# A change to a kernel

A Trainium2 kernel in raw Bass. Each change is traced through the code before it is run; then its result is given, and at the end why.

## The inputs

From the reference program:

~~~python
kernel_name = 'mk_cond_resid_d4_seqx_r2_ed1a04'
~~~

The reference program's inputs, by name, type and shape:

~~~text
x: float32 [2, 2048, 512]
itok_B_0_2: int32 [2]
condB_zX: float32 [2]
condB_zY: float32 [2]
condB_zR: float32 [2]
itok_B_0_6: int32 [2]
condB_tauraws: float32 [2]
cond_256: float32 [2, 128]
condB_bn2: float32 [2]
cond_1024: float32 [2, 512]
L0_cond_W1: float32 [512, 128]
L0_cond_b1: float32 [128]
L0_cond_v: float32 [128]
L2_cond_down_w: float32 [8, 512, 128]
L2_cond_down_b: float32 [8, 128]
L2_cond_up_w: float32 [8, 128, 512]
L2_cond_up_b: float32 [8, 512]
L2_cond_ln_g: float32 [8, 512]
L2_cond_ln_b: float32 [8, 512]
L3_cond_tau_ctx: float32 []
L3_cond_Wg: float32 [512, 1024]
L3_cond_bg: float32 [512]
L3_cond_Wn1: float32 [128, 512]
L3_cond_bn1: float32 [128]
L3_cond_Wsoma: float32 [512, 512]
L3_cond_bsoma: float32 [512]
L3_cond_Wtemp: float32 [512, 512]
L3_cond_btemp: float32 [512]
L3_cond_Wout: float32 [512, 512]
L3_cond_gamma: float32 [512]
L3_cond_beta: float32 [512]
~~~

## The kernel

This version passes the check below. Parts that the changes do not touch are left out, as marked.

~~~python
import math
from contextlib import ExitStack
import concourse.bass as bass
from concourse import mybir
F32 = mybir.dt.float32
F32R = mybir.dt.float32r
I32 = mybir.dt.int32
ALU = mybir.AluOpType
ACT = mybir.ActivationFunctionType
AX = mybir.AxisListType
P = 128
B, T, E = 2, 2048, 512
# ... lines 13 to 16 left out
GN = GT * P
NG = NT // GT
GROUPS = B * NG
LAST = GROUPS - 1
# ... lines 21 to 27 left out
def build_program(nc, x, xT, ptype, zx, zy, zr, profile, tau_raws, wn2, bn2, blend, w1, b1, v,
# ... lines 29 to 31 left out
    with ctx:
        def sb(name, shape, dt=F32, stack=ctx):
            return stack.enter_context(nc.sbuf_tensor(name, shape, dt))
        def sem(name):
            return ctx.enter_context(nc.semaphore(name))
# ... lines 37 to 66 left out
        xr = sb("xr", [P, 2, GT, E])
# ... lines 68 to 98 left out
        with s2:
            def sb2(name, shape, dt=F32):
                return sb(name, shape, dt, s2)
            x2b0 = sb2("x2b0", [P, GT, E])
# ... lines 103 to 111 left out
            wo_h = sb2("wo_h", [P, KE, E], F32R)
            wo_st, wo_l = staged("wo_l", [P, KE, E], s2)
            th = sb2("th", [P, KE, GN], F32R)
            tl = sb2("tl", [P, KE, GN], F32R)
            x2b1 = sb2("x2b1", [P, GT, E])
            xh = sb2("xh", [P, KE, GN], F32R)
            xl = sb2("xl", [P, KE, GN], F32R)
            hb1 = sb2("hb1", [P, GN])
            wn2_rep = sb2("wn2_rep", [P, 2, P])
        z = nar
        x3f = soma
        y_t = tr[:].rearrange("p i d n -> p (i d) n")
        hb = (hb0, hb1)
        junk = hb0[:]
        pairs = ((xh, xl), (th, tl))
        def x3_pair(g):
            return pairs[g % 2]
        def x2_of(q):
            return xr[:, q] if q < 2 else (x2b0, x2b1)[q % 2][:]
        def trace_pair(g):
            return pairs[(g + 1) % 2]
        def product_pair(g):
# ... lines 134 to 140 stand in the diff
        up_mm = sem("up_mm")
        y_add = sem("y_add")
        ln_nmu = sem("ln_nmu")
        ln_ss = sem("ln_ss")
        ln_p = sem("ln_p")
        ln_rs = sem("ln_rs")
        ln_w = sem("ln_w")
        x3_done = sem("x3_done")
        x3T_mm = sem("x3T_mm")
        x3T_hi = sem("x3T_hi")
        x3T_lo = sem("x3T_lo")
        n1_mm = sem("n1_mm")
        n1_act = sem("n1_act")
        mod_mm = sem("mod_mm")
        mod_sig = sem("mod_sig")
        mod_half = sem("mod_half")
        pre_mm = sem("pre_mm")
        ctx_mm = sem("ctx_mm")
        ctx_scan = sem("ctx_scan")
        pre_add = sem("pre_add")
# ... lines 161 to 199 left out
        with s1:
# ... lines 201 to 206 left out
            xts = sb1("xts", [P, 3, KE, GN])
# ... lines 208 to 226 left out
            zin = sb1("zin", [P, B, NT])
            zout = sb1("zout", [P, B, NT])
            rnorm = sb1("rnorm", [P, B, NT])
            typ_i = sb1("typ_i", [P, B], I32)
            typ = sb1("typ", [P, B])
            sel = sb1("sel", [P, 3, B])
            coef = sb1("coef", [P, 5, B])
            cnt = sb1("cnt", [P, B, NT])
            ZX, ZY, NEG_ZR, MID = 0, 1, 3, 4
            tmask = uw[:, 1, 0:B * P].rearrange("p (b l) -> p b l", b=B)
            bmask = dw[:, 1].rearrange("p k a -> p (k a)").rearrange("p (b c d) -> p b c d", b=B, c=NT)
            early = xr[:, 1].rearrange("p g e -> p (g e)")
            hidden_m = early[:, 0:384].rearrange("p (m l) -> p m l", m=3)
            hidden_b = early[:, 384:1152].rearrange("p (m c d) -> p m c d", m=3, c=NT)
            counts = early[:, 1152:1200].rearrange("p (m c) -> p m c", m=3)
            row_bu, row_s, row_beta = ln_g_row[:, 0], ln_g_row[:, 1], gamma_row[:]
            as_slot = lambda t: t.rearrange("p (k u) l -> p k (u l)", k=KE)
            as_tiles = lambda t: t.rearrange("p k (u l) -> p (k u) l", u=1)
            xt_slot = [[xts[:, 0], xts[:, 1], xts[:, 2], as_slot(probT[:])],
# ... lines 246 to 252 stand in the diff
            G4, REP = (5, 0), (7, 0)
            TURNED = ((3, 4, 1, 2), (1, 2, 1, 2))
            POOLED = lambda b, c: (3, 4, 0, 6)[c % 4] if b else (3, 4, 7)[c % 3]
            ids_in = sem("ids_in")
            coef_in = sem("coef_in")
            rows_in = sem("rows_in")
            rows_set = sem("rows_set")
            x_in = [[sem(f"x_in{b}{j}") for j in range(NG)] for b in range(B)]
# ... lines 261 to 269 stand in the diff
            w_lo = sem("w_lo")
            pool_const = sem("pool_const")
            masks_set = sem("masks_set")
            params_set = sem("params_set")
            setup_a = sem("setup_a")
            w1_in = sem("w1_in")
            v_set = sem("v_set")
            hid_mm = sem("hid_mm")
            hid_act = sem("hid_act")
            score_mm = sem("score_mm")
            wlog_set = sem("wlog_set")
            score_use = sem("score_use")
            stat = sem("stat")
            wcol_act = sem("wcol_act")
            wsel_act = sem("wsel_act")
            zsum_mm = sem("zsum_mm")
            blog_set = sem("blog_set")
            bexp_act = sem("bexp_act")
            bx_lo = sem("bx_lo")
            prob_sub = sem("prob_sub")
# ... lines 290 to 308 left out
            with nc.Block() as block:
                def x1_of(n):
                    return xb[:, n // NG, part(n % NG)]
                def beside_rows(b, j, shift):
                    at = GN * j + 1 + shift
                    return beside_dram[b:b + 1, at:at + GN].rearrange("o (c p) e -> p (o c) e", p=P)
                def local_rows(n):
                    b, j = n // NG, n % NG
                    return local_dram[b:b + 1, GN * j:GN * j + GN].rearrange("o (c p) e -> p (o c) e", p=P)
                def beside_landed(eng, b, j):
                    if 0 <= j < NG:
                        eng.wait_ge(beside_out[b][j], 32 if j in (0, NG - 1) else 16)
                @block.sync
                def _(sp):
                    def load_xt(b, j):
                        xT_b = xT[b:b + 1].rearrange("o (k p) t -> p (o k) t", p=P)
                        sp.dma_start(xt_slot[b][j], xT_b[:, :, GN * j:GN * j + GN]).then_inc(xt_in[b][j], 16)
                    def load_x(b, j):
                        x_b = x[b:b + 1].rearrange("o (c p) e -> p (o c) e", p=P)
                        sp.dma_start(xb[:, b, part(j)], x_b[:, part(j)]).then_inc(x_in[b][j], 16)
                    def store_beside(n):
                        b, j = n // NG, n % NG
                        sp.wait_ge(beside_done, n + 1)
                        done = beside_out[b][j]
                        sp.dma_start(beside_rows(b, j, 0), x1_of(n)).then_inc(done, 16)
                        if j == 0:
                            sp.dma_start(beside_dram[b:b + 1, 0], xb[1:2, b, 0]).then_inc(done, 16)
                        elif j == NG - 1:
                            sp.dma_start(beside_dram[b:b + 1, T + 1], xb[P - 2:P - 1, b, NT - 1]).then_inc(done, 16)
                    def store_local(n):
                        sp.wait_ge(local_done, n + 1)
# ... lines 340 to 346 stand in the diff
                            sp.wait_ge(beside_done, GROUPS)
# ... lines 348 to 354 stand in the diff
                        sp.dma_start(b1_sb[:], col(b1)).then_inc(w1_in, 16)
                        sp.dma_start(v_sb[:], col(v)).then_inc(w1_in, 16)
                        for dst, src in ((typ_i[:], ptype), (coef[:, 0], zx), (coef[:, 1], zy),
                                         (coef[:, 2], zr)):
                            sp.dma_start(dst, row(src, P)).then_inc(coef_in, 16)
                        sp.dma_start(ids[:], profile.rearrange("(o n) -> o n", o=1)).then_inc(ids_in, 16)
                        for j in range(1, NG):
                            load_xt(0, j)
                        for j in range(NG):
                            load_x(0, j)
                        sp.wait_ge(ids_in, 16)
                        sp.wait_ge(pool_const, 8)
                        for b in range(B):
                            pid = sp.value_load(ids[0:1, b:b + 1], min_val=0, max_val=7)
                            one = bass.ds(pid, 1)
                            sp.dma_start(db_cols[:, b:b + 1], down_b[one, :].rearrange("o p -> p o"))\
                              .then_inc(cols_in, 16)
                            at = slice(2 * Q * b, 2 * Q * b + 1)
                            sp.dma_start(row_bu[at], up_b[one, :]).then_inc(rows_in, 16)
                            sp.dma_start(row_s[at], ln_b[one, :]).then_inc(rows_in, 16)
# ... lines 375 to 381 left out
                        for j in range(NG):
                            load_xt(1, j)
                        for j in range(NG):
                            load_x(1, j)
                        sp.dma_start(wn1_st[:], chunks(wn1)).then_inc(w_in[2], 16)
                    sp.wait_ge(rows_set, S_ROWS)
                    for b in range(B):
                        for i, t in enumerate((row_bu, row_s)):
                            sp.dma_start(rows_dram[b:b + 1, i], t[2 * Q * b:2 * Q * b + 1]).then_inc(rows_out, 16)
                    store_beside(0)
                    sp.wait_ge(rows_out, 16 * 2 * B)
                    sp.dma_start(gamma_row[:], row(gamma, P)).then_inc(rows2_in, 16)
                    for b in range(B):
                        pid = sp.value_load(ids[0:1, b:b + 1], min_val=0, max_val=7)
                        sp.dma_start(ln_g_row[:, b], ln_g[bass.ds(pid, 1), :].broadcast_to([P, E]))\
                          .then_inc(rows2_in, 16)
                    store_beside(1)
                    sp.wait_ge(hid_mm, 2 * NG)
                    sp.dma_start(wg_st[:, 0:KE], chunks(wg)[:, 0:KE]).then_inc(w_in[0], 16)
                    store_beside(2)
# ... lines 402 to 408 stand in the diff
                    store_beside(5)
                    store_local(5)
                    beside_landed(sp, 1, 0)
                    beside_landed(sp, 1, 1)
                    sp.dma_start(ws_st[:], chunks(wsoma)).then_inc(w2_in[0], 16)
                    store_beside(6)
                    store_local(6)
                    sp.wait_ge(pool_mm, B * NT)
                    sp.dma_start(wo_st[:], chunks(wout)).then_inc(w2_in[2], 16)
                    store_beside(7)
                    store_local(7)
                    beside_landed(sp, 1, 2)
                    beside_landed(sp, 1, 3)
                    sp.dma_start(wt_st[:], chunks(wtemp)).then_inc(w2_in[1], 16)
# ... lines 423 to 428 stand in the diff
                            load_x2(g + 3)
                        sp.wait_ge(o_done, GT * g + GT)
                        sp.dma_start(out_v[:, g:g + 1].rearrange("p u c e -> p (u c) e"), xr[:, g % 2])\
                          .then_inc(o_out, 16)
                    for c in range(GT):
                        sp.wait_ge(o_done, GT * LAST + c + 1)
                        sp.dma_start(out_v[:, LAST:LAST + 1, c].rearrange("p u e -> p (u e)"),
                                     xr[:, LAST % 2, c]).then_inc(o_out, 16)
                    sp.wait_ge(o_out, 16 * (GROUPS - 1 + GT))
                @block.gpsimd
                def _(po):
                    n = [0]
                    def step(ins):
                        n[0] += 1
                        ins.then_inc(pool_const, 1)
                    def settle():
                        po.wait_ge(pool_const, n[0])
                    diag = dict(compare_op=ALU.not_equal, fill=1.0)
                    step(po.memset(ln_g_row[:].rearrange("p b e -> p (b e)"), 0.0))
                    step(po.memset(ident[:], 0.0))
# ... lines 449 to 477 left out
                    for r in range(P // Q):
                        quad = slice(Q * r, Q * r + Q)
                        step(po.affine_select(out=rep[quad, 0:3], in_=rep[quad, 0:3], base=0, pattern=[[0, 3], [-1, NT]],
                                              channel_multiplier=1, **diag))
                    assert n[0] == POOL_N, n[0]
                    flat = lambda t: t.rearrange("p g e -> p (g e)")
                    def channels(n):
                        xg = x1_of(n)
                        po.wait_ge(x1_done, GT * (n + 1))
                        if n:
                            po.wait_ge(local_done, n)
                        po.tensor_tensor(side[:, :, 1:E - 1], xg[:, :, 0:E - 2], xg[:, :, 2:E], ALU.add)\
                          .then_inc(chan, 1)
                        po.tensor_scalar(side[:, :, 0:1], xg[:, :, 1:2], 2.0, None, ALU.mult).then_inc(chan, 1)
                        po.tensor_scalar(side[:, :, E - 1:E], xg[:, :, E - 2:E - 1], 2.0, None, ALU.mult)\
                          .then_inc(chan, 1)
                    def add_up_bias(q):
                        if q == 0:
                            po.wait_ge(rows_out, 16 * 2 * B)
# ... lines 497 to 515 stand in the diff
                    def weight2_low(n, hi, lo, stage):
                        po.wait_ge(w2_hi, n)
                        po.tensor_tensor(lo, stage, f32(hi), ALU.subtract).then_inc(w2_lo, 1)
                    def add_row(q, i, to, done):
                        b = q // NG
                        po.dma_start(to, rows_dram[b:b + 1, i].rearrange("(p c) e -> p c e", p=1)
                                     .broadcast_to([P, GT, E]), accum_op=ALU.add).then_inc(done, 16)
                    def add_shift(q):
                        po.wait_ge(x3T_mm, KE * q + KE)
                        add_row(q, 1, xr[:, q % 2], shift_add[q % 2])
                    def rstd(ready, ss, eps, rs, n, chain, done, c):
                        po.wait_ge(ready, n + 1)
                        po.tensor_tensor(rs[:, c:c + 1], ss[:, c:c + 1], eps, ALU.add).then_inc(chain, 1)
                        po.wait_ge(chain, n + 1)
                        po.tensor_tensor(rs[:, c:c + 1], rs[:, c:c + 1], NEG_HALF, ALU.pow).then_inc(done, 1)
                    channels(0)
                    add_up_bias(0)
                    channels(1)
                    add_before(0)
                    add_up_bias(1)
                    add_after(0)
                    channels(2)
                    weight_low(0, wn1_h[:], wn1_l[:], wn1_st[:])
                    add_before(1)
                    channels(3)
                    add_after(1)
                    weight_low(1, wg_h[:, 0:KE], wg_l[:, 0:KE], wg_st[:, 0:KE])
                    channels(4)
                    for c in range(GT):
                        rstd(ln_ss, ss_a, EPSILON, rs_a, c, ln_p, ln_rs, c)
# ... lines 546 to 567 stand in the diff
                            rstd(o_ss, ss_o, EPSILON_4, rs_o, GT * g + c, o_p, o_rs, c)
                @block.scalar
                def _(act):
                    def load(dst, src):
                        act.dma_start(dst, src).then_inc(params_in, 16)
                        n_params[0] += 16
                    with nc.allow_non_contiguous_dma(reason="small parameters"):
                        load(taus[:, 0:1], row(tau_ctx, P))
                        load(taus[:, 1:3], row(tau_raws, P))
                        load(wn2_col[:], wn2.rearrange("d p -> p d"))
                        load(bias_n2[:], row(bn2, P))
                        for d in range(2):
                            load(blend_sb[:, d], col(blend[d]))
                        load(bias_g[:], col(bg))
                        load(bias_soma[:], col(bsoma))
                        load(bias_temp[:], col(btemp))
                        load(bias_n1[:], col(bn1))
                    assert n_params[0] == N_PARAMS
                    def tanh(b, j):
                        n = NG * b + j
# ... lines 588 to 612 left out
                            act.wait_ge(prob_sub, NG * b + j + 1)
                            act.activation(prob[:, part(j)], prob[:, part(j)], ACT.Exp).then_inc(prob_act, 1)
                    def sums_raw(b):
                        act.wait_ge(g4_mm, NG * (b + 1))
                        act.activation(g_raw[:], bank[G4[b]][:], ACT.Copy).then_inc(g_cp, 1)
                    def sums_hi(b):
                        act.wait_ge(rep_mm, b + 1)
                        act.activation(g_hl[:, b], bank[REP[b]][:], ACT.Copy).then_inc(g_hi, 1)
                    def bw_evict(b, j):
                        act.wait_ge(bxT_mm, NG * b + j + 1)
                        if b > 0:
                            act.wait_ge(pool_mm, NT * (b - 1) + GT * (j + 1))
                        act.activation(bw_hl[0:64, part(j)].rearrange("k c t -> k (c t)"),
                                       bank[TURNED[b][j]][0:64], ACT.Copy).then_inc(bw_cp, 1)
                    def probT_evict(b, j):
                        act.wait_ge(probT_mm, NG * b + j + 1)
                        act.activation(probT[:, part(j)].rearrange("p c l -> p (c l)"), bank[TURNED[b][j]][:],
                                       ACT.Copy).then_inc(probT_cp, 1)
                    def mix_local(n):
                        b = n // NG
# ... lines 633 to 640 stand in the diff
                        b = n // NG
                        act.wait_ge(mix_v, n + 1)
                        act.wait_ge(chan, 3 * (n + 1))
                        act.activation(x1_of(n), x1_of(n), ACT.Identity, scale=coef[:, ZY, b:b + 1])\
                           .then_inc(beside_done, 1)
                    def x2_evict(q):
                        if q == 0:
                            beside_landed(act, 0, 1)
                        for k in ks:
                            act.wait_ge(x2T_mm, KE * q + k + 1)
                            act.activation(wide[:, k], bank[X2T(q)[k]][:], ACT.Identity,
                                           bias=up_cols[:, q // NG, k:k + 1]).then_inc(x2T_ev, 1)
                    def relu(q):
                        act.wait_ge(down_mm, q + 1)
                        act.activation(z[:], bank[DOWN(q)][:], ACT.Relu, bias=db_cols[:, q // NG:q // NG + 1])\
                           .then_inc(z_act, 1)
                    def ln_moments(q, c):
                        n = GT * q + c + 1
                        act.wait_ge(y_add, n)
                        act.activation(nmu_a[:, c:c + 1], sum_a[:, c:c + 1], ACT.Copy, scale=-1.0 / E)\
# ... lines 661 to 679 left out
                            n = 2 * g + d + 1
                            act.wait_ge(mod_mm, n)
                            act.activation(mod[:, d], bank[MOD[d]][:], ACT.Tanh, bias=bias_n2[:, d:d + 1], scale=0.5)\
                               .then_inc(mod_sig, 1)
                            act.wait_ge(mod_sig, n)
                            act.activation(mod[:, d], mod[:, d], ACT.Identity, bias=ONE, scale=0.5)\
                               .then_inc(mod_half, 1)
                    def keep_ctx(g, k):
                        act.wait_ge(ctx_scan, KE * g + k + 1)
                        act.activation(carry[:, k, 0:1], hb[k % 2][:, GN - 1:GN], ACT.Copy).then_inc(ctx_kept, 1)
                    def sigmoid_gate(g, k):
                        act.wait_ge(pre_add, KE * g + k + 1)
                        act.activation(wgb[:, k % 2], wgb[:, k % 2], ACT.Tanh, bias=bias_g[:, k:k + 1],
                                       scale=0.5)\
                           .then_inc(wg_act, 1)
                    def keep_traces(g, k):
                        act.wait_ge(tr_scan, 2 * (KE * g + k + 1))
                        act.activation(carry[:, k, 1:3], tr[:, k % 2, :, GN - 1], ACT.Copy).then_inc(carried, 1)
                    def trace_hi(g, k):
                        act.wait_ge(blended, KE * g + k + 1)
# ... lines 700 to 706 stand in the diff
                        act.wait_ge(gated, KE * g + k + 1)
                        act.activation(soma[:, k], bank[SOMA[k]][:], ACT.Gelu,
                                       bias=bias_soma[:, k:k + 1]).then_inc(soma_act, 1)
                    def gate(g, k):
                        act.wait_ge(temp_mm, KE * g + k + 1)
                        act.activation(wide[:, k], bank[TEMP[k]][:], ACT.Tanh,
                                       bias=bias_temp[:, k:k + 1], scale=0.5).then_inc(gate_act, 1)
                    def product_hi(g, k):
                        act.wait_ge(prod, KE * g + k + 1)
                        act.activation(product_pair(g)[0][:, k], wide[:, k], ACT.Copy).then_inc(prod_hi, 1)
                    def out_moments(g, c):
                        n = GT * g + c + 1
                        act.wait_ge(out_mm, n)
                        act.activation(hb1[:], bank[OUT[c]][:], ACT.Identity, accum_out=sum_o[:, c:c + 1])\
                           .then_inc(o_sum, 1)
                        act.wait_ge(o_sum, n)
                        act.activation(nmu_o[:, c:c + 1], sum_o[:, c:c + 1], ACT.Copy, scale=-1.0 / E)\
                           .then_inc(o_nmu, 1)
                        act.wait_ge(o_nmu, n)
                        act.activation(junk, bank[OUT[c]][:], ACT.Square, bias=nmu_o[:, c:c + 1],
# ... lines 727 to 793 left out
                    beside_landed(act, 0, 3)
# ... lines 795 to 801 left out
                    for g in range(GROUPS):
# ... lines 803 to 812 left out
                        if g == 0:
                            weight_hi(2, wo_h[:], wo_st[:])
# ... lines 815 to 846 left out
                def _(pe):
                    def hidden(b, j):
# ... lines 849 to 852 left out
                        elif b == 1 and j == 0:
                            pe.wait_ge(hid_act, NG)
                        elif b == 1 and j == 1:
                            pe.wait_ge(g_cp, 1)
                        elif b == 1:
# ... lines 858 to 862 left out
                    def scores(b, j):
# ... lines 864 to 867 left out
                        elif b == 1 and j < 2:
                            pe.wait_ge(probT_cp, 3 + j)
                        elif b == 1:
# ... lines 871 to 913 left out
                    def prob_transposes(b, j):
# ... lines 915 to 917 left out
                        elif j < 2:
# ... lines 919 to 925 left out
                    def pooled(b, c):
# ... lines 927 to 934 left out
                        elif n == 1:
                            pe.wait_ge(probT_cp, 2)
                        elif b == 0 and c >= 3:
                            pe.wait_ge(x1_done, n - 2)
                        elif b and c < 2:
                            pe.wait_ge(x1_done, NT)
                        elif b and c == 2:
                            pe.wait_ge(g_lo, B)
                        elif b and c == 3:
                            pe.wait_ge(norm, B)
                        elif b:
                            pe.wait_ge(x1_done, n - 3)
                        acc = bank[POOLED(b, c)][:]
                        pe.matmul(acc, probT[:, c], xb[:, b, c], start=True, stop=False)
                        pe.matmul(acc, bw_hl[:, c], g_hl[:, b], start=False, stop=True).then_inc(pool_mm, 1)
                    def split3(acc, wh, wl, xh_, xl_, start, stop):
                        pe.matmul(acc, wl, xh_, start=start, stop=False)
                        pe.matmul(acc, wh, xl_, start=False, stop=False)
                        return pe.matmul(acc, wh, xh_, start=False, stop=stop)
                    def by_x3(g, acc, w_h, w_l, off, cols):
                        xh, xl = x3_pair(g)
                        for i in ks:
                            ins = split3(acc, w_h[:, off + i, cols], w_l[:, off + i, cols], xh[:, i], xl[:, i],
                                         i == 0, i == KE - 1)
                        return ins
                    def chunk(k):
# ... lines 961 to 967 stand in the diff
                        for k in ks:
                            if q == 0 and k >= 2:
                                pe.wait_ge(x2T_ev, k - 1)
                            if g >= 0 and k == 0:
                                pe.wait_ge(mod_sig, 2 * g + 2)
                            if g >= 0 and k == 2:
                                pe.wait_ge(pre_add, KE * g + 2)
                            if g >= 0 and k == 3:
                                pe.wait_ge(ctx_scan, KE * g + 2)
                            for c in range(GT):
                                last = pe.transpose(bank[X2T(q)[k]][:, chunk(c)], x2_of(q)[:, c, chunk(k)], ident[:])
                            last.then_inc(x2T_mm, 1)
                    def down(q):
                        b = q // NG
                        pe.wait_ge(lw_in[b], 32)
                        pe.wait_ge(x2T_ev, KE * q + 3)
                        for k in ks:
                            if k == KE - 1:
                                pe.wait_ge(x2T_ev, KE * q + KE)
# ... lines 987 to 1003 left out
                    def x3_transposes(q):
                        pe.wait_ge(x3_done, GT * q + GT)
                        for k in ks:
                            if q == 0 and k >= 2:
                                pe.wait_ge(x3T_hi, k - 1)
                            for c in range(GT):
                                last = pe.transpose(bank[X3T(q)[k]][:, chunk(c)], xr[:, q % 2, c, chunk(k)], ident[:])
                            last.then_inc(x3T_mm, 1)
                    def front(g):
# ... lines 1013 to 1022 left out
                        for k in ks:
                            if k == 0:
                                pe.wait_ge(x3T_hi, KE * g + 3)
                            elif k == 1:
                                pe.wait_ge(n1_act, g + 1)
                            elif k == 2:
# ... lines 1029 to 1034 left out
                            elif k == 1 and g > 0:
                                pe.wait_ge(o_done, GT * g)
                            elif k == 3:
# ... lines 1038 to 1048 left out
                    def soma_in(g, k, adapted):
# ... lines 1050 to 1053 left out
                        elif k == 1:
                            pe.wait_ge(ctx_scan, KE * g + 3)
                        elif k == 2 and adapted:
                            pe.wait_ge(x2T_ev, KE * (g + 1) + 1)
                        elif k == 2:
                            pe.wait_ge(mod_sig, 2 * g + 2)
                        elif adapted:
# ... lines 1061 to 1077 left out
                    def output(g):
                        ph, pl = product_pair(g)
                        for c in range(GT):
                            for i in ks:
                                if c == 0:
                                    pe.wait_ge(prod_lo, KE * g + i + 1)
                                last = split3(bank[OUT[c]][:], ph[:, i, chunk(c)], pl[:, i, chunk(c)],
                                              wo_h[:, i], wo_l[:, i], i == 0, i == KE - 1)
# ... lines 1086 to 1149 left out
                    for g in range(GROUPS):
# ... lines 1151 to 1167 left out
                def _(ve):
# ... lines 1169 to 1190 left out
                    mask(ve.tensor_tensor(coef[:, MID], coef[:, ZX], coef[:, ZY], ALU.add))
                    settle()
                    mask(ve.tensor_scalar(coef[:, MID], coef[:, MID], -2.0, 1.0, ALU.mult, ALU.add))
                    settle()
                    mask(ve.tensor_tensor(coef[:, MID], coef[:, MID], coef[:, 2], ALU.add))
# ... lines 1196 to 1198 left out
                    mask(ve.tensor_tensor(sel[:, 2], sel[:, 0], sel[:, 1], ALU.add))
                    settle()
                    mask(ve.tensor_scalar(sel[:, 2], sel[:, 2], -1.0, 1.0, ALU.mult, ALU.add))
                    settle()
                    ve.wait_ge(pool_const, POOL_N)
                    for b in range(B):
# ... lines 1205 to 1209 left out
                        for m in (1, 2):
                            for dst, src in kinds:
                                mask(ve.scalar_tensor_tensor(dst, src(m), sel[:, m, b:b + 1], dst,
                                                             ALU.mult, ALU.add))
# ... lines 1214 to 1219 left out
                    def read_scores(b, j):
# ... lines 1221 to 1228 left out
                        ve.tensor_tensor(prob[:, part(j)], acc, tmask[:, one].broadcast_to([P, GT, P]),
                                         ALU.add).then_inc(score_use, 1)
                        ve.wait_ge(score_use, k + 1)
                        link(ve.tensor_reduce(imax[:, b, part(j)], prob[:, part(j)], AX.X, ALU.max), False)
                    def softmax_in(b):
# ... lines 1234 to 1236 left out
                        link(ve.tensor_tensor(blog[:], bmask[:, b], bmax[:, one].broadcast_to([P, NT, NT]), ALU.add))
# ... lines 1238 to 1252 left out
                    def normalise_out(b):
# ... lines 1254 to 1258 left out
                        link(ve.tensor_reduce(zout[:, b], bexp[:], AX.X, ALU.add), False)
                    def normalise(b):
                        ve.wait_ge(prob_act, NG * (b + 1))
                        link(ve.tensor_reduce(zin[:, b], prob[:], AX.X, ALU.add))
                        link(ve.tensor_tensor(zin[:, b], zin[:, b], zout[:, b], ALU.add))
# ... lines 1264 to 1269 left out
                    def x1(b, c):
                        n = NT * b + c
                        ve.wait_ge(pool_mm, n + 1)
                        ve.scalar_tensor_tensor(xb[:, b, c], bank[POOLED(b, c)][:], rnorm[:, b, c:c + 1],
                                                xb[:, b, c], ALU.mult, ALU.add).then_inc(x1_done, 1)
# ... lines 1275 to 1278 left out
                    def stencil(n):
# ... lines 1280 to 1283 left out
                        ve.scalar_tensor_tensor(s, flat(side), coef[:, ZX, b:b + 1], s, ALU.mult, ALU.add)\
                          .then_inc(local_done, 1)
                    def rows():
# ... lines 1287 to 1289 left out
                        made(ve.tensor_tensor(row_s, row_s, row_beta, ALU.add))
# ... lines 1291 to 1301 left out
                    def params_alpha():
                        ve.wait_ge(setup_a, 1)
                        param(ve.tensor_scalar(alpha[:], alpha[:], 1.0, None, ALU.add))
                        param(ve.reciprocal(alpha[:], alpha[:]), False)
                    def params_blend():
                        ve.wait_ge(setup_a, 2)
                        param(ve.tensor_tensor(blend_t[:, 2], blend_w[:, 0], blend_w[:, 1], ALU.add))
# ... lines 1309 to 1316 left out
                    def y_sum(q, c):
                        ve.wait_ge(up_mm, GT * q + c + 1)
                        if q == 0 and c == 0:
                            beside_landed(ve, 0, 2)
                        ve.scalar_tensor_tensor(y_t[:, c], bank[UP(q)[c]][:], 1.0, x2_of(q)[:, c],
                                                ALU.mult, ALU.add, accum_out=sum_a[:, c:c + 1]).then_inc(y_add, 1)
                    def ln_weigh(q, c):
# ... lines 1324 to 1326 left out
                        ve.scalar_tensor_tensor(y_t[:, c], y_t[:, c], nmu_a[:, c:c + 1], ln_g_row[:, q // NG],
                                                ALU.add, ALU.mult).then_inc(ln_w, 1)
                    def ln_apply(q, c):
# ... lines 1330 to 1333 left out
                        ve.scalar_tensor_tensor(xr[:, q % 2, c], y_t[:, c], rs_a[:, c:c + 1], x2_of(q)[:, c],
                                                ALU.mult, ALU.add).then_inc(x3_done, 1)
# ... lines 1336 to 1340 left out
                    def logits(g, k):
# ... lines 1342 to 1346 left out
                        elif not first:
                            ve.wait_ge(ctx_kept, KE * (g - 1) + k + 3)
                        ve.tensor_tensor_scan(h, alpha[:, 0:1].broadcast_to([P, GN]), bank[CTX[k]][:],
                                              0.0 if first else carry[:, k, 0:1], ALU.mult, ALU.add)\
# ... lines 1351 to 1353 left out
                        ve.tensor_tensor(w, bank[PRE[k]][:], h, ALU.add).then_inc(pre_add, 1)
                    def traces(g, k):
# ... lines 1356 to 1358 left out
                        ve.scalar_tensor_tensor(w, w, 1.0, x3f[:, k], ALU.add, ALU.mult).then_inc(gated, 1)
                        ve.wait_ge(gated, KE * g + k + 1)
                        for d in range(2):
                            if k == 0:
                                ve.wait_ge(mod_half, 2 * g + d + 1)
                            ve.scalar_tensor_tensor(t[:, d], w, blend_w[:, d, k:k + 1], mod[:, d],
                                                    ALU.mult, ALU.mult).then_inc(tr_in, 1)
                        if not first:
                            ve.wait_ge(carried, KE * (g - 1) + k + 1)
                        for d in range(2):
                            ve.wait_ge(tr_in, 2 * (KE * g + k) + d + 1)
                            ve.tensor_tensor_scan(t[:, d], alpha[:, 1 + d:2 + d].broadcast_to([P, GN]), t[:, d],
                                                  0.0 if first else carry[:, k, 1 + d:2 + d], ALU.mult, ALU.add)\
                              .then_inc(tr_scan, 1)
                    def blend_traces(g, k):
                        t = tr[:, k % 2]
                        ve.wait_ge(tr_scan, 2 * (KE * g + k + 1))
                        ve.wait_ge(carried, KE * g + k + 1)
                        ve.tensor_tensor(t[:, 1], t[:, 0], t[:, 1], ALU.add).then_inc(blended, 1)
                    def trace_lo(g, k):
# ... lines 1379 to 1385 stand in the diff
                        ve.wait_ge(soma_act, KE * g + k + 1)
                        ve.wait_ge(gate_act, KE * g + k + 1)
                        ve.scalar_tensor_tensor(wide[:, k], wide[:, k], 1.0, soma[:, k], ALU.add, ALU.mult).then_inc(prod, 1)
                    def product_lo(g, k):
                        ph, pl = product_pair(g)
                        ve.wait_ge(prod_hi, KE * g + k + 1)
                        ve.tensor_tensor(pl[:, k], wide[:, k], f32(ph[:, k]), ALU.subtract).then_inc(prod_lo, 1)
                    def out_apply(g, c):
                        t = wgb[:, c % 2]
                        n = GT * g + c + 1
                        if c == 0:
                            ve.wait_ge(shift_add[g % 2], 16 * (g // 2 + 1))
                        ve.wait_ge(o_ss, n)
                        ve.scalar_tensor_tensor(t, bank[OUT[c]][:], nmu_o[:, c:c + 1], gamma_row[:],
                                                ALU.add, ALU.mult).then_inc(o_w, 1)
                        ve.wait_ge(o_w, n)
                        ve.wait_ge(o_rs, n)
                        ve.scalar_tensor_tensor(xr[:, g % 2, c], t, rs_o[:, c:c + 1], xr[:, g % 2, c],
                                                ALU.mult, ALU.add).then_inc(o_done, 1)
                    read_scores(0, 0)
# ... lines 1406 to 1479 left out
                    for g in range(GROUPS):
# ... lines 1481 to 1567 left out
~~~

## The check

Each version is built for the chip and then run in the instruction-level simulator with its race detector on. The run must end, and the outputs must be finite and agree with the reference within bounds. A version can fail by a data race, a semaphore race, a deadlock, NaN or inf, wrong values, a read of memory that it has not written, or a refusal by the build. The simulator fills memory that was never written with NaN and refuses most reads of bytes that still belong to an earlier tile.

## Change 1, to the kernel above

~~~diff
--- before.py
+++ after.py
@@ -134,7 +134,7 @@
             return pairs[g % 2]
         x2T_mm = sem("x2T_mm")
         x2T_ev = sem("x2T_ev")
-        row_add = sem("row_add")
+        row_add = [sem(f"row_add{i}") for i in range(2)]
         shift_add = [sem(f"shift_add{i}") for i in range(2)]
         down_mm = sem("down_mm")
         z_act = sem("z_act")
@@ -246,7 +246,9 @@
                        [wg_raw[:, 0:KE], wg_raw[:, KE:], wg_st[:, 0:KE], wg_st[:, KE:]]]
             side = as_tiles(xts[:, 2])
             def local_of(n):
-                return xr[:, n] if n < 2 else as_tiles(xts[:, n % 2])
+                if n < 2:
+                    return xr[:, n]
+                return (as_tiles(xts[:, 0]), as_tiles(xts[:, 1]), x2b0[:])[(n - 2) % 3]
             HID = ((0, 1, 0, 1), (0, 5, 0, 5))
             SCORE = ((2, 3, 2, 3), (1, 2, 1, 2))
             COLS = 6
@@ -261,9 +263,9 @@
             xt_in = [[sem(f"xt_in{b}{j}") for j in range(NG)] for b in range(B)]
             beside_out = [[sem(f"beside_out{b}{j}") for j in range(NG)] for b in range(B)]
             local_out = [sem(f"local_out{q}") for q in range(GROUPS)]
-            x2_in = sem("x2_in")
-            before_add = sem("before_add")
-            after_add = sem("after_add")
+            x2_in = [sem(f"x2_in{i}") for i in range(2)]
+            before_add = [sem(f"before_add{i}") for i in range(2)]
+            after_add = [sem(f"after_add{i}") for i in range(2)]
             w_in = [sem(f"w_in{i}") for i in range(3)]
             wn2_set = sem("wn2_set")
             w_hi = sem("w_hi")
@@ -340,7 +342,7 @@
                         sp.dma_start(local_rows(n), local_of(n)).then_inc(local_out[n], 16)
                     def load_x2(q):
                         if q == 2:
-                            beside_landed(sp, 0, 0)
+                            sp.wait_ge(local_out[GROUPS - 1], 16)
                         elif q == 3:
                             sp.wait_ge(x1_done, B * NT)
                             sp.wait_ge(local_done, GROUPS)
@@ -348,7 +350,7 @@
                         else:
                             sp.wait_ge(x3_done, GT * (q - 1))
                         sp.wait_ge(local_out[q], 16)
-                        sp.dma_start(x2_of(q), local_rows(q)).then_inc(x2_in, 16)
+                        sp.dma_start(x2_of(q), local_rows(q)).then_inc(x2_in[q % 2], 16)
                     with nc.allow_non_contiguous_dma(reason="small parameters"):
                         sp.dma_start(w1_sb[:], w1.rearrange("(k p) a -> p k a", p=P)).then_inc(w1_in, 16)
                         load_xt(0, 0)
@@ -402,7 +404,6 @@
                     store_local(2)
                     sp.dma_start(wg_st[:, KE:], chunks(wg)[:, KE:]).then_inc(w_in[1], 16)
                     store_beside(3)
-                    load_x2(2)
                     store_local(3)
                     store_beside(4)
                     store_local(4)
@@ -423,6 +424,7 @@
                     sp.wait_ge(blog_set, B)
                     sp.wait_ge(score_use, B * NG)
                     load_adapter(sp, 1, sp.value_load(ids[0:1, 1:2], min_val=0, max_val=7))
+                    load_x2(2)
                     out_v = out.rearrange("b (u c p) e -> p (b u) c e", p=P, c=GT)
                     for g in range(GROUPS - 1):
                         if g + 3 < GROUPS:
@@ -497,19 +499,19 @@
                         if q < 2:
                             po.wait_ge(local_done, q + 1)
                         else:
-                            po.wait_ge(x2_in, 16 * (q - 1))
-                        add_row(q, 0, x2_of(q), row_add)
+                            po.wait_ge(x2_in[q % 2], 16 * (q // 2))
+                        add_row(q, 0, x2_of(q), row_add[q % 2])
                     def add_before(q):
                         b, j = q // NG, q % NG
-                        po.wait_ge(row_add, 16 * (q + 1))
+                        po.wait_ge(row_add[q % 2], 16 * (q // 2 + 1))
                         beside_landed(po, b, j - 1)
                         beside_landed(po, b, j)
-                        po.dma_start(x2_of(q), beside_rows(b, j, -1), accum_op=ALU.add).then_inc(before_add, 16)
+                        po.dma_start(x2_of(q), beside_rows(b, j, -1), accum_op=ALU.add).then_inc(before_add[q % 2], 16)
                     def add_after(q):
                         b, j = q // NG, q % NG
-                        po.wait_ge(before_add, 16 * (q + 1))
+                        po.wait_ge(before_add[q % 2], 16 * (q // 2 + 1))
                         beside_landed(po, b, j + 1)
-                        po.dma_start(x2_of(q), beside_rows(b, j, 1), accum_op=ALU.add).then_inc(after_add, 16)
+                        po.dma_start(x2_of(q), beside_rows(b, j, 1), accum_op=ALU.add).then_inc(after_add[q % 2], 16)
                     def weight_low(i, hi, lo, stage):
                         po.wait_ge(w_hi, i + 1)
                         po.tensor_tensor(lo, stage, f32(hi), ALU.subtract).then_inc(w_lo, 1)
@@ -546,22 +548,25 @@
                     weight_low(2, wg_h[:, KE:], wg_l[:, KE:], wg_st[:, KE:])
                     channels(5)
                     add_shift(0)
-                    add_up_bias(2)
                     channels(6)
                     channels(7)
                     weight2_low(1, ws_h[:], ws_l[:], ws_st[:])
                     for g in range(GROUPS):
-                        if g + 2 < GROUPS:
+                        if g == 1:
+                            add_before(g + 1)
+                            add_after(g + 1)
+                        if g and g + 2 < GROUPS:
                             add_before(g + 2)
-                            if g == 0:
-                                weight2_low(2, wo_h[:], wo_l[:], wo_st[:])
                             add_after(g + 2)
                         if g == 0:
+                            weight2_low(2, wo_h[:], wo_l[:], wo_st[:])
                             weight2_low(3, wt_h[:], wt_l[:], wt_st[:])
                         if g < LAST:
                             for c in range(GT):
                                 rstd(ln_ss, ss_a, EPSILON, rs_a, GT * (g + 1) + c, ln_p, ln_rs, c)
                             add_shift(g + 1)
+                        if g == 0:
+                            add_up_bias(2)
                         if g + 3 < GROUPS:
                             add_up_bias(g + 3)
                         for c in range(GT):
@@ -633,8 +638,10 @@
                         act.wait_ge(x1_done, GT * (n + 1))
                         if n < 2:
                             act.wait_ge(masks_set, S_MASKS)
-                        elif n >= 4:
-                            act.wait_ge(local_out[n - 2], 16)
+                        elif n == 4:
+                            beside_landed(act, 0, 0)
+                        elif n > 4:
+                            act.wait_ge(local_out[n - 3], 16)
                         act.activation(local_of(n), x1_of(n), ACT.Identity, bias=coef[:, MID, b:b + 1],
                                        scale=coef[:, NEG_ZR, b:b + 1]).then_inc(mix_u, 1)
                     def scale_beside(n):
@@ -700,7 +707,7 @@
                         if g > 0:
                             act.wait_ge(out_mm, GT * g)
                         elif k == 0:
-                            act.wait_ge(local_out[GROUPS - 2], 16)
+                            act.wait_ge(local_out[GROUPS - 3], 16)
                         act.activation(trace_pair(g)[0][:, k], tr[:, k % 2, 1], ACT.Copy).then_inc(t_hi, 1)
                     def soma_gelu(g, k):
                         act.wait_ge(soma_mm, KE * g + k + 1)
@@ -961,7 +968,7 @@
                         return slice(P * k, P * k + P)
                     def x2_transposes(q):
                         g = q - 1
-                        pe.wait_ge(after_add, 16 * (q + 1))
+                        pe.wait_ge(after_add[q % 2], 16 * (q // 2 + 1))
                         if q == 0:
                             pe.wait_ge(hid_act, B * NG)
                             pe.wait_ge(x1_done, NT)
@@ -1379,7 +1386,7 @@
                         th, tl = trace_pair(g)
                         ve.wait_ge(t_hi, KE * g + k + 1)
                         if g == 0 and k == 0:
-                            ve.wait_ge(local_out[GROUPS - 1], 16)
+                            ve.wait_ge(local_out[GROUPS - 2], 16)
                         ve.tensor_tensor(tl[:, k], tr[:, k % 2, 1], f32(th[:, k]), ALU.subtract)\
                           .then_inc(t_lo, 1)
                     def product(g, k):
~~~

### Trace

**Step 1. Hunks.**
- `row_add` becomes two semaphores indexed by parity.
- `local_of(n)` for n >= 2 rotates over `xts[:, 0]`, `xts[:, 1]` and `x2b0`.
- `x2_in`, `before_add` and `after_add` are split by parity.
- `load_x2(2)` waits for `local_out[7]` and increments `x2_in[q % 2]`. Its call moves from after `store_beside(3)` to just before the output loop.
- Pool waits become `16 * (q // 2)` or `16 * (q // 2 + 1)`. `add_up_bias(2)` moves into g = 0; `add_before(2)` and `add_after(2)` move to g = 1.
- `mix_local(4)` waits for `beside_out[0][0]`; n > 4 waits for `local_out[n - 3]`.
- `trace_hi` waits for `local_out[5]`, `trace_lo` for `local_out[6]`, and `x2_transposes` for the parity semaphore.

**Step 2. Slots.** Calls such as `store_beside(7)` with b = 1, j = 3 give NG = 4 and GROUPS = 8; T = 2048 gives GT = 4, GN = 512. The new map is: 0 and 1 in `xr`; 2 and 5 in `xts[:, 0]`; 3 and 6 in `xts[:, 1]`; 4 and 7 in `x2b0`. `as_tiles(xts[:, 0])` is [P, 4, 512], and `x2b0[:]` is [P, 4, 512] in F32. Shapes match, and both lie in SBUF, which ACT, DVE and a DMA may access. No tensor is added.

**Step 3. What does `x2b0` alias when `mix_local(4)` writes it?** `s2` is closed before `with s1`, so their space is shared. `x2b0` is the first visible `s2` tensor, 4 * 512 * 4 = 8192 bytes per partition, the size of one `xb` group. The allocation of `xb` is left out; the old load of `x2b0` guarded it with `beside_landed(sp, 0, 0)`, which points to x1 group 0. The new ACT write uses the same condition. For j = 0 it is 32, covering both `x1_of(0)` and the single row `xb[1:2, b, 0]`. The Trainium skill's DMA page says only the full increment shows that data has moved; two DMAs of 16 make 32 here, so both must finish. Their issue waited for `beside_done` >= 1, behind `mix_v` 1 and `chan` 3, so the neighbour reads of Pool had ended. PE reads of `xb[:, 0, 0..3]` ended before `x1`, through `pool_mm`. In addition `mix_local(4)` waits for `x1_done` >= 20. Group 0 has no printed later reader: the adds read `beside_dram`.

**Step 4. Reuse of the three slots.**
- n = 5 waits for `local_out[2]`: the `xts[:, 0]` store has ended.
- n = 6 waits for `local_out[3]`: `xts[:, 1]`.
- n = 7 waits for `local_out[4]`: `x2b0`.
- `load_x2(2)` overwrites `x2b0` only after `local_out[7]` is 16, and the store of n = 7 was issued after `local_done` 8. The store of n = 4 is covered through n = 7.
- It then waits for `local_out[2]`, so its DRAM source has landed.

**Step 5. Do `th` and `tl` start too early?** The old waits were 6 for `th` and 7 for `tl`, the last users of `xts[:, 0]` and `xts[:, 1]`. Those are now 5 and 6, exactly the new waits. If `tl` also touched `xts[:, 0]`, `t_hi` >= 1 already carries `local_out[5]`. Group 7 no longer lives there. `x2b1` keeps its waits `x1_done` 32, `local_done` 8 and `beside_done` 8, which cover `side`.

**Step 6. Removed waits on SP.** The early call gave SP `beside_out[0][0]` and `local_out[2]`. The loads between the two positions are `ws_st`, `wo_st`, `wt_st` and an adapter. `ws_st` and `wt_st` have waits for batch 1 groups, and `wo_st` has `pool_mm`. None names a slot guarded by the removed pair. The body of `load_adapter` is left out.

**Step 7. Parity values.**
- q = 0: `row_add[0]` 16. q = 1: `row_add[1]` 16. q = 2: `x2_in[0]` 16, then 32 on each add semaphore [0]. q = 3: `x2_in[1]` 16, then 32 on [1].
- q = 4: `x2_in[0]` 32, adds 48. q = 7: `x2_in[1]` 48, adds 64.

Each count equals the DMAs issued on that parity up to q.

**Step 8. Can a wait be met by another DMA's increments?** In g = 0, rows 2 and 3 may be in flight together; they now use different semaphores. In g = 1, `after_add[0]` of q = 2 overlaps `before_add[1]` of q = 3, again separate. For q = 4 on parity 0, the load waits for `x3_done` 12, which is x3 of q = 2 and comes after PE passed `after_add[0]` >= 32. For q = 5, `x3_done` 16 does the same for q = 3. For q = 3 against q = 1, Pool's `add_shift(1)` first waits for `x3T_mm` 8, after `x2_transposes(1)`. For q = 2 against q = 0 the same Pool wait holds. `x2_in` follows the same load chain.

**Step 9. Deadlock in the new Pool order?** In g = 0 Pool does both weight subtractions, the LN rstd of q = 1, `add_shift(1)`, up-bias 2 and 3, then the output rstd of group 0. Up-bias 2 needs `load_x2(2)`, whose `local_out[7]` needs `channels(7)`, earlier on Pool. Up-bias 3 needs SP's g = 0 load, issued before SP waits for `o_done` 4.

The adds of q = 2 are now behind the `o_ss` waits of group 0. Does PE need `after_add[0]` 32 before `output(0)`? `x2_transposes(2)` uses g = 1 and waits on `pre_add` and `ctx_scan` of group 1, while `front(1)` waits for `o_done` 4. The PE loop body is left out, yet these waits tie q = 2 to iteration 1, after group 0's output. In g = 1 the adds of 2 come before its LN rstd, so `x3_done` 12 for `load_x2(4)` is reachable before `add_up_bias(4)`.

**Step 10. ACT against SP.** `mix_local(5)` needs `store_local(2)`, `mix_local(6)` needs `store_local(3)` and `mix_local(7)` needs `store_local(4)`. Each store depends on ACT work of its own number or less, `store_beside(4)` before `store_local(4)` included: its `scale_beside(4)` has no dependency on group 7. No cycle appears.

**Step 11. Values.** The adds onto `x2b0` stay row, before, after, each behind the completion of the last. Beside rows for q = 2 wait on j = 1, 2 and 3. `weight2_low(2)` keeps its `w2_hi` wait. Four more semaphores are created; the full total cannot be formed.

**Step 12. Weighing.** No fault was found. The riskiest access is ACT writing `x2b0` over x1 group 0 in `mix_local(4)`; `beside_landed(act, 0, 0)` closes it. The remaining doubt is in unprinted allocations and the PE order. The forecast is that the version passes.

Verdict before the run: it passes the check (chance of passing: 84 in 100).

### Result

The version passed the check. It also gave the right result on a Trainium2 chip.

## Why change 1 passed

A near version failed with a semaphore race:

~~~text
SemaphoreRace: Pool (I-427) waits for semaphore $200 x2_in >= 16, which can be met by SP (I-228) (incremented it to 16) and also by SP (I-233) (incremented it to 32): on hardware the wait may pass after either.
~~~

From that version to this one (the hunks that bear on the fault; 2 others are left out):

~~~diff
--- before.py
+++ after.py
@@ -264,7 +264,7 @@
             beside_out = [[sem(f"beside_out{b}{j}") for j in range(NG)] for b in range(B)]
             local_out = [sem(f"local_out{q}") for q in range(GROUPS)]
-            x2_in = sem("x2_in")
-            before_add = sem("before_add")
-            after_add = sem("after_add")
+            x2_in = [sem(f"x2_in{i}") for i in range(2)]
+            before_add = [sem(f"before_add{i}") for i in range(2)]
+            after_add = [sem(f"after_add{i}") for i in range(2)]
             w_in = [sem(f"w_in{i}") for i in range(3)]
             wn2_set = sem("wn2_set")
@@ -351,5 +351,5 @@
                             sp.wait_ge(x3_done, GT * (q - 1))
                         sp.wait_ge(local_out[q], 16)
-                        sp.dma_start(x2_of(q), local_rows(q)).then_inc(x2_in, 16)
+                        sp.dma_start(x2_of(q), local_rows(q)).then_inc(x2_in[q % 2], 16)
                     with nc.allow_non_contiguous_dma(reason="small parameters"):
                         sp.dma_start(w1_sb[:], w1.rearrange("(k p) a -> p k a", p=P)).then_inc(w1_in, 16)
@@ -500,17 +500,17 @@
                             po.wait_ge(local_done, q + 1)
                         else:
-                            po.wait_ge(x2_in, 16 * (q - 1))
-                        add_row(q, 0, x2_of(q), row_add)
+                            po.wait_ge(x2_in[q % 2], 16 * (q // 2))
+                        add_row(q, 0, x2_of(q), row_add[q % 2])
                     def add_before(q):
                         b, j = q // NG, q % NG
-                        po.wait_ge(row_add, 16 * (q + 1))
+                        po.wait_ge(row_add[q % 2], 16 * (q // 2 + 1))
                         beside_landed(po, b, j - 1)
                         beside_landed(po, b, j)
-                        po.dma_start(x2_of(q), beside_rows(b, j, -1), accum_op=ALU.add).then_inc(before_add, 16)
+                        po.dma_start(x2_of(q), beside_rows(b, j, -1), accum_op=ALU.add).then_inc(before_add[q % 2], 16)
                     def add_after(q):
                         b, j = q // NG, q % NG
-                        po.wait_ge(before_add, 16 * (q + 1))
+                        po.wait_ge(before_add[q % 2], 16 * (q // 2 + 1))
                         beside_landed(po, b, j + 1)
-                        po.dma_start(x2_of(q), beside_rows(b, j, 1), accum_op=ALU.add).then_inc(after_add, 16)
+                        po.dma_start(x2_of(q), beside_rows(b, j, 1), accum_op=ALU.add).then_inc(after_add[q % 2], 16)
                     def weight_low(i, hi, lo, stage):
                         po.wait_ge(w_hi, i + 1)
~~~

The riskiest consequence of moving `load_x2(2)` is that SP now issues it just before the loop whose first trip issues `load_x2(3)`. The second load waits for `x1_done`, `local_done`, `beside_done` and `local_out[3]`. None of them says that load 2 has landed, or that Pool has passed its wait for it.

The near version has one `x2_in`. Its message says that Pool's wait for 16 can be met by SP I-228, which reaches 16, or by SP I-233, which reaches 32; only `load_x2` increments it, so these are its first two calls, loads 2 and 3. The Trainium skill's DMA page gives the chip rule: engines finish independently, so two DMAs in flight on one semaphore can fill a count before the first has landed. Pool's row accumulate could then touch `x2b0` while the load still writes it.

`x2_in[q % 2]` with `16 * (q // 2)` separates the two loads. Load 4 returns to parity 0 only after `x3_done` 12, which lies behind the use of group 2.

In the kernel before the change, `add_up_bias(2)` stood before `channels(6)`. Load 3 needed `beside_done` 8, whose `scale_beside(7)` waits for `chan` 24, and so the later `channels(7)`, which ordered Pool's wait first. The move removed that protection. `row_add`, `before_add` and `after_add` are split the same way; whether they would race when shared is not run.

The trace in hindsight. The forecast was right. Step 8 decided it: it asks whether another DMA can meet a wait, separates groups 2 and 3 by parity, and orders group 4 behind `x3_done` 12. It dwells on the row and neighbour adds and treats the two loads only as "`x2_in` follows the same load chain", though they are the pair behind the message. The counts in step 7 recompute correctly, up to 48 and 64 for q = 7. Steps 3 and 9 rested on the left-out `xb` allocation and PE loop body, and step 6 on the left-out body of `load_adapter`; the pass and the right chip result settle those doubts for this version.

To carry over. When a DMA load is moved next to another load that increments the same semaphore, check what now orders the second load behind the consumer's wait for the first, or behind the completion of the first. That order may have come from the consumer's old place in its own queue.
